# A change to a kernel

A Trainium2 kernel in raw Bass. Each change is traced through the code before it is run; then its result is given, and at the end why.

## The inputs

From the reference program:

~~~python
kernel_name = 'mk_flamingo_gated_d4_seqx_r8_6d53f1'
~~~

The reference program's inputs, by name, type and shape:

~~~text
x: float32 [16, 256, 128]
ctx_1024: float32 [16, 64, 128]
mask_Bx1xSxS2_ik1: int32 [16, 1, 256, 64]
g_xattn: float32 [4]
g_ffn: float32 [4]
L0_xattn_WQ: float32 [16, 128, 64]
L0_xattn_WK: float32 [16, 128, 64]
L0_xattn_WV: float32 [16, 128, 64]
L0_xattn_WO: float32 [1024, 128]
L0_ffn_weight: float32 [128, 128]
L0_ffn_bias: float32 [128]
L0_ffn_delta_w: float32 [128, 4]
L0_ffn_delta_act: float32 [1]
L1_xattn_Wv: float32 [8, 8]
L1_xattn_Wk: float32 [8, 8]
L1_xattn_Wq: float32 [8, 8]
L1_ffn_proj: float32 [128, 16]
L1_ffn_C1: float32 [16, 64]
L1_ffn_Win1: float32 [129, 64]
L1_ffn_Wout1: float32 [512, 64]
L1_ffn_C2: float32 [16, 64]
L1_ffn_Win2: float32 [513, 64]
L1_ffn_Wout2: float32 [128, 64]
L2_xattn_w_sim: float32 [384]
L2_xattn_b_sim: float32 [1]
L2_xattn_W_qv: float32 [512, 128]
L2_xattn_b_qv: float32 [128]
L2_ffn_input_ids: int32 [2, 64]
L2_ffn_gate_w: float32 [16, 128]
L2_ffn_gate_b: float32 [16]
L2_ffn_w13: float32 [16, 128, 128]
L2_ffn_w2: float32 [16, 128, 64]
L2_ffn_w13_s: float32 [128, 128]
L2_ffn_w2_s: float32 [128, 64]
L3_xattn_Wq: float32 [128, 128]
L3_xattn_bq: float32 [128]
L3_xattn_Wk: float32 [128, 128]
L3_xattn_bk: float32 [128]
L3_xattn_Wv: float32 [128, 128]
L3_xattn_bv: float32 [128]
L3_xattn_Wp: float32 [128, 128]
L3_xattn_bp: float32 [128]
L3_ffn_Wg: float32 [128, 8]
L3_ffn_W_in: float32 [8, 128, 512]
L3_ffn_W_out: float32 [8, 256, 128]
~~~

## The kernel

This version passes the check below. Parts that the changes do not touch are left out, as marked.

~~~python
import concourse.bass as bass
from concourse import mybir
from contextlib import ExitStack
class Steps:
    def __init__(self, eng, sem):
        self.eng, self.sem, self.n, self.base = eng, sem, 0, 0
    def __call__(self, ins):
        ins.then_inc(self.sem, 1)
        self.n += 1
        self.eng.wait_ge(self.sem, self.base + self.n)
    def loop(self, start, end, per, body):
        before = self.n
# ... lines 13 to 17 left out
def flamingo_stack(nc, A, out):
    f32, bf16, i32, u32 = mybir.dt.float32, mybir.dt.bfloat16, mybir.dt.int32, mybir.dt.uint32
    ALU, ACT, AX = mybir.AluOpType, mybir.ActivationFunctionType, mybir.AxisListType
    MUL, ADD, SUB, MAX, MIN = ALU.mult, ALU.add, ALU.subtract, ALU.max, ALU.min
    ds = bass.ds
    B, S, D, T = 16, 256, 128, 64
    NT = B * S // 128
    H, HD = 16, D // 16
    TPG = 4
    NG = NT // TPG
    BPG = TPG * 128 // S
    GW = TPG * 128
    HT = H * T
# ... lines 31 to 36 left out
    ROUND = 1.5 * 2 ** 22
    ctx = ExitStack()
    with ctx:
        def sb(name, shape, dt=f32):
            return ctx.enter_context(nc.sbuf_tensor(name, shape, dt))
        def sem(name):
            return ctx.enter_context(nc.semaphore(name))
# ... lines 44 to 47 left out
        stats = sb("stats", [128, NT, 6])
        mean, rstd = sb("mean", [128, NT]), sb("rstd", [128, NT])
        lnt = sb("lnt", [128, 4, NT])
        ctxT = sb("ctxT", [128, B * T])
        big_a, big_b = sb("big_a", [128, B * HT]), sb("big_b", [128, B * HT])
        att = sb("att", [128, 4 * HT])
# ... lines 54 to 56 left out
        xn = sb("xn", [128, 2, TPG, D])
        xnT = sb("xnT", [128, 2, GW])
# ... lines 59 to 63 left out
        tg = sb("tg", [128, 8])
        ident = sb("ident", [128, 128])
        identb = sb("identb", [128, 128], bf16)
        head_of = sb("head_of", [128, H])
# ... lines 68 to 72 left out
        head8 = sb("head8", [128, H // 2])
        causal = sb("causal", [2 * T, 128], bf16)
        ones = sb("ones", [1, 128])
        warm = sb("warm", [1, 8])
        rows = sb("rows", [1, 4, D])
        wblk = sb("wblk", [128, 3, D])
# ... lines 79 to 81 left out
        khat = sb("khat", [128, B * T])
        deltas = sb("deltas", [128, 5])
        qsc = sb("qsc", [128, 3, 16])
        wq0, wq0T = sb("wq0", [128, D]), sb("wq0T", [128, D])
        lg = sb("lg", [128, NT, E1])
        kconst = sb("kconst", [128, 3, E1])
        gateb = sb("gateb", [128, NE2])
# ... lines 89 to 94 stand in the diff
        ln_var, ln_root = sem("ln_var"), sem("ln_root")
        tables_done, pool_set = sem("tables_done"), sem("pool_set")
        kernel0_mm, kernel0_evac = sem("kernel0_mm"), sem("kernel0_evac")
# ... lines 98 to 100 left out
        class Att:
            def __init__(self):
                self.xn, self.xT, self.xT_evac = sem("att_xn"), sem("att_xT"), sem("att_xT_evac")
                self.scores, self.nmax, self.nmT = sem("att_scores"), sem("att_nmax"), sem("att_nmT")
                self.nmT_evac, self.shifted, self.exp = sem("att_nmT_evac"), sem("att_shifted"), sem("att_exp")
                self.v, self.v_evac, self.ready = sem("att_v"), sem("att_v_evac"), sem("att_ready")
                self.pT, self.pT_evac = sem("att_pT"), sem("att_pT_evac")
                self.o, self.o_read, self.normed = sem("att_o"), sem("att_o_read"), sem("att_normed")
        class Narrow:
            def __init__(self):
                self.xn, self.xT, self.xT_evac = sem("n_xn"), sem("n_xT"), sem("n_xT_evac")
# ... lines 112 to 119 left out
        class Front:
            def __init__(self):
                self.xn, self.xT, self.xT_evac = sem("front_xn"), sem("front_xT"), sem("front_xT_evac")
                self.lg, self.lg_evac = sem("front_lg"), sem("front_lg_evac")
        att_sems, narrow = Att(), Narrow()
        front_sems = Front()
# ... lines 126 to 132 stand in the diff
                                                   sem("r_z2"), sem("r_z2s"))
        r_o, r_o_read = sem("r_o"), sem("r_o_read")
        m = type("L2Attention", (), {name: sem(f"m_{name}") for name in (
            "g2", "rb", "rb_evac", "u", "u_evac", "xn", "xT", "xT_evac", "s", "max", "sub", "exp", "normed", "pT", "pT_evac",
# ... lines 137 to 225 left out
        deviation, var3, tmp3 = (lnt[:, k] for k in range(3))
        pr, small3 = scratch(att, 0, 128, NT, NE3 + TOP3), scratch(att, 384, 128, 8, TOP3, NT)
        limits = scratch(att, 896, 128, NE3, NT)
        slot_var, slot_root, slot_tmp, slot_shift = (scratch(att, 1920 + 80 * k, 128, NE3, ST3) for k in range(4))
        mask_int = big_a[:, 0:B * S].bitcast(i32)
        notmask = big_a[:, B * S:B * S * 3 // 2].bitcast(bf16).rearrange("p (b s) -> p b s", b=B)
        pT = att[:, 0:2 * HT].rearrange("p (i c s) -> p i c s", i=4, c=2)
        qT = vals[:, 4:8, :].rearrange("p (n a) d -> p n (a d)", n=2)
# ... lines 234 to 240 stand in the diff
        g1s, g2s, z1s, z2s = (scratch(big_a, 5376 + 512 * k, 128, GW) for k in range(4))
        estats = scratch(big_a, 7424, 128, NT, 6)
        hT = scratch(big_a, 8192, 128, 4, GW)
        block = ctx.enter_context(nc.Block())
        w0 = big_b[:, 0:4 * 16 * 128].rearrange("p (w h d) -> p w h d", w=4, h=H)
        wqT, wkT, wvT, wo = (w0[0:64, k] for k in range(4))
        wqkT = big_b[:, 4 * 2048:5 * 2048].rearrange("p (h d) -> p h d", h=H)
        g0 = big_a[:, :].rearrange("p (b n) -> p b n", b=B)
        g1, g3 = (store[:, 0:B * HT // 2].rearrange("p (b n) -> p b n", b=B) for store in (big_b, big_a))
        @block.sync
        def _(sp):
            for dst, src in ((wkT, "wkT0"), (wqT, "wqT0")):
                sp.dma_start(dst, A[src]).then_inc(dma_wqk, 16)
# ... lines 254 to 259 stand in the diff
            for half in range(2):
                sp.dma_start(causal[T * half:T * half + T, :], A["causal"]).then_inc(dma_const, 16)
                sp.dma_start(negI[64 * half:64 * half + 64, :], A["negI"][:, 0:HT // 2]).then_inc(dma_const, 16)
            for r in range(4):
                for part in range(2):
                    at = 32 * r + 8 * part
# ... lines 266 to 277 stand in the diff
            sp.dma_start(rows3.rearrange("(p a r) c -> p a (r c)", p=128, r=8),
                         blank.rearrange("p r c -> p (r c)").unsqueeze(1).broadcast_to([128, ST3 * NE3 // 8, 8 * W3])
                         ).then_inc(dma_fill, 16)
            sp.dma_start(outs3.rearrange("(p r) d -> p r d", p=128),
                         blank[:, 0, 0:D].unsqueeze(1).broadcast_to([128, TOP3 * NT, D])).then_inc(dma_fill, 16)
            sp.wait_ge(layer_done, 1)
            sp.dma_start(ctxN, A["ctxN"]).then_inc(dma_w[1], 16)
            for half in range(2):
                sp.dma_start(mask_int[64 * half:64 * half + 64, :].rearrange("p (b s) -> p b s", b=B),
                             A["mask"]).then_inc(dma_w[1], 16)
            sp.wait_ge(layer_done, 3)
            for dst, src in ((w_in3, "w_in3"), (w_out3, "w_out3")):
                sp.dma_start(dst, A[src]).then_inc(dma_w[2], 16)
            sp.dma_start(wblk[:, :, :], A["blk3"]).then_inc(dma_blk, 16)
            for g in range(NG):
                sp.wait_ge(e.cT_evac, g + 1)
                sp.dma_start(gates2[g].rearrange("e (t p) -> (e t) p", p=128), cT).then_inc(dma_gates, 16)
                if g > 1:
                    sp.wait_ge(e.act, (NC2 - 1) * (g - 1))
                sp.wait_ge(dma_gates, 16 * (g + 1))
                for chunks, done in ((slice(0, FIRST2), dma_gb_first), (slice(FIRST2, 8), dma_gb[0])) if g == 0 else (
                        (slice(0, 8), dma_gb[g % 2]),):
                    for half in range(2):
                        one = gates2[g].rearrange("(c h) n -> h c n", h=2)[half, chunks]
                        sp.dma_start(gb[64 * half:64 * half + 64, g % 2, chunks],
                                     one.unsqueeze(0).broadcast_to([64] + list(one.shape))).then_inc(done, 16)
            sp.wait_ge(dma_slots, SLOTTED)
            for n in range(2):
                sp.wait_ge(dma_second[n], SLOTTED // 2)
# ... lines 307 to 310 left out
            sp.wait_ge(dma_slots, RETURNED)
            for n in range(5):
                groups = [g for g in range(NG) if RETURN_OF[g] == n]
                columns = slice(groups[0] * GW, (groups[-1] + 1) * GW)
                for k in range(TOP3):
                    rows_k = outs3[k * B * S:(k + 1) * B * S].rearrange("(p t) d -> p (t d)", p=128)
                    sp.dma_start(yt[:, k, columns], rows_k[:, columns]).then_inc(dma_span[n], 16)
            for g in range(NG):
                sp.wait_ge(k3.added, g + 1)
                sp.dma_start(out[:, TPG * g:TPG * g + TPG, :], x[:, TPG * g:TPG * g + TPG, :]).then_inc(dma_x, 16)
            sp.wait_ge(dma_x, 16 + 16 * NG)
        @block.tensor
        def _(pe):
            def fold_layer0():
                pe.wait_ge(dma_wqk, 32)
                for n in range(8):
# ... lines 327 to 329 left out
                    for k in range(4):
                        h = 4 * (n % 4) + k
                        mm = nc.tensor.matmul(bank[n][:, k * 128:(k + 1) * 128], a[:, h], b[:, h],
# ... lines 333 to 343 stand in the diff
                    if b:
                        pe.wait_ge(s.xT_evac, b)
                    for j in range(2):
                        mm = nc.tensor.transpose(bank[6][:, j * 128:(j + 1) * 128], xn[:, 0, j], ident[:, :])
# ... lines 348 to 386 left out
                def weighted(j, half):
                    for c in range(4):
                        k = 4 * half + c
# ... lines 390 to 402 stand in the diff
                        first_tile(b + 1)
                        score(b + 1, 1, 0)
# ... lines 405 to 427 left out
            def narrow_attention(L, s, G, down2=None):
# ... lines 429 to 431 left out
                def to_features(b):
                    pe.wait_ge(s.xn, t0 + b + 1)
# ... lines 434 to 445 left out
                def queries(b):
                    pe.wait_ge(s.xT_evac, t0 + b + 1)
                    dst = bank[7][:, S:2 * S] if b < 2 else bank[6][:, 0:S]
                    nc.tensor.matmul(dst, wblk[:, 1], xnT[:, b % 2, 0:S], start=True, stop=True).then_inc(s.q, 1)
# ... lines 450 to 610 left out
                def layer3():
                    last = NC2 * NG - LAG
# ... lines 613 to 657 left out
                    ranks(NB3 - 1, bank[3][:, 384:456])
                if wide:
# ... lines 660 to 672 stand in the diff
                for n in range(2):
                    nc.tensor.matmul(bank[3 + n][0:96, :], w2x.rearrange("p k e -> p (k e)"), ctxT[:, n * 512:(n + 1) * 512],
# ... lines 675 to 686 left out
            def quantised_ffn():
                pe.wait_ge(weights_ready, 2)
                nc.tensor.transpose(bank[2][:, 0:128], wq0[:, :], ident[:, :]).then_inc(kernel0_mm, 1)
# ... lines 690 to 695 left out
                def turn(g, first=False, last=False):
# ... lines 697 to 699 left out
                    for j in range(TPG):
                        dst = bank[1][:, j * 128:(j + 1) * 128]
                        nc.tensor.matmul(dst, xnT[:, 0, j * 128:(j + 1) * 128], wq0T[:, :], start=True, stop=False)
                        mm = nc.tensor.matmul(dst, ones[:, :], rows[:, ROW_L0], start=False, stop=True)
                    mm.then_inc(q_o, 1)
# ... lines 705 to 711 stand in the diff
                turn(NG - 1, last=True)
            def mumoe(features_s, similarities):
# ... lines 714 to 718 left out
                def features(g):
                    if g in (0, 1, 2):
                        pe.wait_ge(front_sems.xn, g + 1)
# ... lines 722 to 927 left out
                    pe.wait_ge(front_sems.xn, F2S["xn"] + g + 1)
# ... lines 929 to 988 left out
            def experts3():
# ... lines 990 to 1024 left out
                for q in range(1, len(chunks)):
                    if q + 1 < len(chunks):
                        features(q + 1)
                    up(q)
# ... lines 1029 to 1038 stand in the diff
            pe.wait_ge(g_built, B)
            narrow_attention(1, narrow, g1)
            pe.wait_ge(layer_done, 3)
# ... lines 1042 to 1053 left out
        def _(act):
            def fold_weights():
                for n in range(0, 8, 2):
                    act.wait_ge(kernel0_mm, n + 1)
                    act.wait_ge(kernel0_evac, n)
                    src = bank[n][:, :]
                    if n < 4:
                        nc.scalar.copy(wqkT[:, 4 * n:4 * n + 4], src.rearrange("p (h d) -> p h d", h=4)).then_inc(kernel0_evac, 1)
                    else:
                        m = 2 * (n - 4)
                        for par in range(2):
# ... lines 1065 to 1079 stand in the diff
                        t = 2 * b + j
                        ins = nc.scalar.activation(xn[:, 0, j], x[:, t], ACT.Identity, bias=lnt[:, 2, t:t + 1],
                                                   scale=rstd[:, t:t + 1])
                    ins.then_inc(s.xn, 1)
                def feature_evac(b):
                    act.wait_ge(s.xT, b + 1)
                    nc.scalar.copy(xnT[:, 0, 0:S], bank[6][:, 0:S]).then_inc(s.xT_evac, 1)
                def maxima_evac(b):
                    act.wait_ge(s.nmT, b + 1)
                    nc.scalar.copy(msplitT[:, 0:128], bank[6][:, S:S + 64].bitcast(bf16)).then_inc(s.nmT_evac, 1)
                def exponentials(b):
                    act.wait_ge(s.shifted, b + 1)
                    for j in range(2):
                        for h in range(2):
                            nc.scalar.activation(probs[:, j, h * 512:(h + 1) * 512], bank[2 * j + h][:, :],
                                                 ACT.Exp, scale=scale).then_inc(s.exp, 1)
                def turned_evac(b, k):
# ... lines 1097 to 1112 stand in the diff
                            .then_inc(s.v_evac, 1)
                    if b + 2 < B:
                        norms(b + 2)
# ... lines 1116 to 1123 left out
            def narrow_attention(L, s, scale):
                wide, t0 = L == 3, 0 if L == 1 else B
                def feature_evac(b):
                    act.wait_ge(s.xT, t0 + b + 1)
                    nc.scalar.copy(xnT[:, b % 2, 0:S], bank[7 if wide and b < 2 else 6][:, 0:S]).then_inc(s.xT_evac, 1)
# ... lines 1129 to 1132 left out
                def maxima_evac(b):
                    act.wait_ge(s.nmT, t0 + b + 1)
                    nmT = bank[4][:, 0:128] if wide else bank[6][:, S:S + 128]
                    nc.scalar.copy(msplitT[:, :], nmT.bitcast(bf16)).then_inc(s.nmT_evac, 1)
                def exponentials(b):
                    act.wait_ge(s.shifted, t0 + b + 1)
                    for half in range(2):
                        nc.scalar.activation(pT[:, 2 * half:2 * half + 2].rearrange("p i c s -> p (i c s)"),
                                             psum[:, 1024 * half:1024 * (half + 1)], ACT.Exp, scale=scale).then_inc(s.exp, 1)
                def output_evac(b):
                    act.wait_ge(s.o, t0 + b + 1)
                    nc.scalar.copy(oF.rearrange("p c s -> p (c s)"), bank[7]).then_inc(s.o_evac, 1)
                def turned_evac(b):
                    act.wait_ge(s.yT, b + 1)
                    if b and b < B - 1:
                        nc.scalar.copy(xnT[:, :, S:2 * S], bank[6].rearrange("p (n s) -> p n s", n=2)).then_inc(s.yT_evac, 1)
                    else:
                        nc.scalar.copy(xnT[:, 1, S:2 * S], bank[6][:, S:2 * S]).then_inc(s.yT_evac, 1)
                def added_features():
                    act.wait_ge(front_sems.xT, F3S["xT"] + 1)
                    nc.scalar.copy(xnT[:, 0, S:2 * S], bank[1][:, 0:S]).then_inc(front_sems.xT_evac, 1)
                def last_features():
                    act.wait_ge(front_sems.xT, F3S["xT"] + 2)
                    nc.scalar.copy(xnT[:, 0, 0:S], bank[0][:, 0:S]).then_inc(front_sems.xT_evac, 1)
# ... lines 1157 to 1176 left out
                if wide:
                    added_features()
                    turned_evac(B - 1)
# ... lines 1180 to 1194 stand in the diff
                    nc.scalar.activation(rb[:, n * 512:(n + 1) * 512], bank[3 + n][0:96, :], ACT.Identity,
                                         bias=colb[0:96, COL_BSIM:COL_BSIM + 1]).then_inc(m.rb_evac, 1)
                for n in range(4):
                    act.wait_ge(m.u, n + 1)
                    nc.scalar.copy(u2[:, 4 * n:4 * n + 4], bank[(5, 6, 7, 3)[n]][0:T, :].rearrange("p (b d) -> p b d", b=4)) \
                        .then_inc(m.u_evac, 1)
            def quantised_ffn():
                act.wait_ge(kernel0_mm, 8 + 2 * H + 1)
                nc.scalar.copy(wq0T[:, :], bank[2][:, 0:128]).then_inc(kernel0_evac, 1)
                similarity_tables()
                with act.Fori(0, NG) as g:
                    act.wait_ge(q_xT, g + 1)
                    nc.scalar.copy(xnT[:, 0], bank[0][:, :]).then_inc(q_xT_evac, 1)
            def mumoe(first_similar):
                def gate_evac(g):
                    act.wait_ge(r_aT, g + 1)
                    nc.scalar.copy(aT, bank[0][0:48, :]).then_inc(r_aT_evac, 1)
                def rank_gates(g, k):
                    act.wait_ge(r_g, g + 1)
                    nc.scalar.copy((g1s, g2s)[k], bank[1 + k][:, :]).then_inc(r_g_evac, 1)
# ... lines 1215 to 1222 left out
                def delta_roots(q):
                    tiles = slice(q * NT // 4, (q + 1) * NT // 4)
                    act.wait_ge(ent_delta, q + 1)
                    nc.scalar.activation(et2[:, tiles], et1[:, tiles], ACT.Sqrt).then_inc(ent_sqrt, 1)
# ... lines 1227 to 1290 left out
            def experts2():
                def features(g):
                    act.wait_ge(front_sems.xT, F2S["xT"] + g + 1)
                    nc.scalar.copy(xnT_all[:, g * GW:(g + 1) * GW], bank[7][:, :]).then_inc(front_sems.xT_evac, 1)
# ... lines 1295 to 1298 left out
                def gate_evac(g):
# ... lines 1300 to 1302 left out
                    nc.scalar.copy(cT, bank[7][0:64, 0:128]).then_inc(e.cT_evac, 1)
# ... lines 1304 to 1321 left out
            def experts3():
# ... lines 1323 to 1330 left out
                def features(q):
# ... lines 1332 to 1335 left out
                    nc.scalar.copy(xsT[:, q % 2, 0:w], bank[0][:, 0:w]).then_inc(m.xT_evac, 1)
# ... lines 1337 to 1355 left out
                for g in range(NG):
                    act.wait_ge(dma_span[RETURN_OF[g]], 16 + 16 * TOP3)
                    for k in (0, 1) if g in SCALED_GROUPS else (1,):
                        for t in range(TPG * g, TPG * g + TPG):
                            row = yt[:, k, t * D:(t + 1) * D]
# ... lines 1361 to 1378 stand in the diff
            quantised_ffn()
            narrow_attention(1, narrow, D ** -0.5)
            act.wait_ge(layer_done, 3)
            ln_roots(2)
# ... lines 1383 to 1385 left out
            narrow_attention(3, narrow, HD ** -0.5)
            experts3()
        @block.gpsimd
        def _(pool):
            step = Steps(pool, pool_step)
            def spread_keys(G):
                with pool.Fori(0, B) as b:
                    nc.gpsimd.tensor_tensor(G[:, ds(b, 1), :].rearrange("p a (h t) -> p (a h) t", h=H // 2),
                                            khat[:, ds(b * T, T)].unsqueeze(1).broadcast_to([128, H // 2, T]),
                                            head8[:, :].unsqueeze(2).broadcast_to([128, H // 2, T]), MUL).then_inc(g_built, 1)
# ... lines 1396 to 1398 left out
            def attention_norms(n, s):
# ... lines 1400 to 1402 left out
                for b in range(B):
# ... lines 1404 to 1412 left out
                    ins.then_inc(s.xn, 1)
                    if n == 1 and b == 1:
                        masks(MASKED_FIRST, B)
                    if n == 2:
                        pool.wait_ge(s.xn, t0 + b + 1)
# ... lines 1418 to 1424 left out
            def quantised_ffn():
                with pool.Fori(0, NG) as g:
                    pool.wait_ge(q_rounded, g + 1)
                    blocks = [xn[:, k].rearrange("p j (n k) -> p (j n) k", k=32) for k in range(2)]
# ... lines 1429 to 1484 left out
            def similarity_norms():
                pool.wait_ge(stats_ready, 4)
                pool.wait_ge(front_sems.xT, NG)
                for g in range(NG):
# ... lines 1489 to 1495 left out
                    ins.then_inc(m.xn, 1)
            def norms_and_keys():
                def norms(g):
# ... lines 1499 to 1503 left out
                    ins.then_inc(front_sems.xn, 1)
                def keys(b):
                    nc.gpsimd.tensor_tensor(g3[:, b].rearrange("p (h t) -> p h t", h=H // 2),
                                            khat[:, b * T:(b + 1) * T].unsqueeze(1).broadcast_to([128, H // 2, T]),
                                            head8[:, :].unsqueeze(2).broadcast_to([128, H // 2, T]), MUL).then_inc(g_built, 1)
# ... lines 1509 to 1513 left out
                pool.wait_ge(keys_evac, 7)
# ... lines 1515 to 1543 left out
            def from_slots():
                q = 0
                for ex in range(NE3):
                    for i in range(ST3):
# ... lines 1548 to 1550 left out
                        if i % TPG == 0:
                            pool.wait_ge(k3.numbered, LOAD_OF[q - 1] + 1)
                        nc.gpsimd.indirect_dma_start(
# ... lines 1554 to 1560 stand in the diff
            pool.wait_ge(layer_done, 1)
            similarity_keys()
            quantised_ffn()
# ... lines 1564 to 1578 left out
        def _(dve):
            step = Steps(dve, dve_step)
            tensor_scalar, tensor_tensor, stt = (nc.vector.tensor_scalar, nc.vector.tensor_tensor,
# ... lines 1582 to 1584 left out
            def fold_weights():
                for n in range(1, 8, 2):
                    dve.wait_ge(kernel0_mm, n + 1)
                    dve.wait_ge(kernel0_evac, n)
                    src = bank[n][:, :]
                    if n < 4:
                        nc.vector.tensor_copy(wqkT[:, 4 * n:4 * n + 4], src.rearrange("p (h d) -> p h d", h=4)).then_inc(kernel0_evac, 1)
                    else:
                        m = 2 * (n - 4)
                        for par in range(2):
# ... lines 1595 to 1611 stand in the diff
                step(stt(t, t, -0.5, v, MUL, MUL))
                step(stt(dst, t, 1.5, r, ADD, MUL))
            def ln_statistics(n):
                me, ve, mo, vo = (stats[:, :, k] for k in (1, 2, 4, 5))
                step(tensor_tensor(lnt[:, 0], me, mo, SUB))
                step(tensor_tensor(mean[:, :], me, mo, ADD))
                step(tensor_scalar(mean[:, :], mean[:, :], 0.5, None, MUL))
                step(tensor_tensor(lnt[:, 1], ve, vo, ADD))
# ... lines 1620 to 1626 stand in the diff
                step(tensor_tensor(lnt[:, 0, tiles], me, mo, SUB))
                step(tensor_tensor(mean[:, tiles], me, mo, ADD))
                step(tensor_scalar(mean[:, tiles], mean[:, tiles], 0.5, None, MUL))
                step(tensor_tensor(lnt[:, 1, tiles], ve, vo, ADD))
                step(stt(lnt[:, 2, tiles], lnt[:, 0, tiles], 0.25, lnt[:, 0, tiles], MUL, MUL))
            def first_root(tiles):
                v, r = lnt[:, 3, tiles], rstd[:, tiles]
                step(stt(v, lnt[:, 1, tiles], 1.0 / D, lnt[:, 2, tiles], MUL, ADD))
                step(tensor_scalar(v, v, LN_EPS, None, ADD))
                step(tensor_scalar(r.bitcast(i32), v.bitcast(i32), -0.5, float(0x5f3759df), MUL, ADD))
            def better_root(tiles):
                v, r, w = lnt[:, 3, tiles], rstd[:, tiles], lnt[:, 0, tiles]
                step(tensor_tensor(w, r, r, MUL))
                step(stt(w, w, -0.5, v, MUL, MUL))
                step(stt(r, w, 1.5, r, ADD, MUL))
            def norm(dst, t):
                return tensor_scalar(dst, x[:, t], mean[:, ds(t, 1)], rstd[:, ds(t, 1)], SUB, MUL)
            def residual(n, t, o, out_read, count, tiles=1, statistics=True):
                view = x[:, ds(t, tiles), :]
                gate = tg[:, n // 2 + 4 * (n % 2):n // 2 + 4 * (n % 2) + 1]
                stt(view, o.rearrange("p (j d) -> p j d", d=D), gate, view, MUL, ADD).then_inc(out_read, 1)
                dve.wait_ge(out_read, count)
                if statistics:
                    token_statistics(t, tiles)
            def token_statistics(t, tiles):
# ... lines 1652 to 1657 stand in the diff
                        dve.wait_ge(s.scores, 2 * b + j + 1)
                        ins = nc.vector.tensor_reduce(nmax[:, j], psum[:, 1024 * j:1024 * (j + 1)].rearrange(
                            "p (h t) -> p h t", t=T), AX.X, MAX, negate=True)
                    step(ins)
                def split(b):
# ... lines 1663 to 1665 left out
                    tensor_tensor(parts[:, :, 8:16], both, parts[:, :, 0:8], SUB).then_inc(s.nmax, 1)
                def normalised(b, j):
                    p = probs[:, j].rearrange("p (h t) -> p h t", t=T)
                    dve.wait_ge(s.exp, 4 * b + 2 * j + 2)
                    step(nc.vector.tensor_reduce(rsum[:, j, 0:H], p, AX.X, ADD))
# ... lines 1671 to 1680 stand in the diff
                    if b:
                        token_statistics(2 * b - 2, 2)
# ... lines 1683 to 1689 left out
            def narrow_attention(L, s, last_output):
# ... lines 1691 to 1693 left out
                def maxima(b, j):
                    dve.wait_ge(s.nat, 2 * t0 + 2 * b + j + 1)
                    nc.vector.tensor_reduce(nmax[:, j], psum[:, 2048:3072].rearrange("p (h t) -> p h t", t=T),
                                            AX.X, MAX, negate=True).then_inc(s.free, 1)
                def split(b):
# ... lines 1699 to 1702 left out
                    tensor_tensor(parts[:, :, 4:8], both, parts[:, :, 0:4], SUB).then_inc(s.split, 1)
# ... lines 1704 to 1717 left out
                def output(b):
# ... lines 1719 to 1722 left out
                    tensor_tensor(y.rearrange("p j (k a d) -> p (j k) a d", a=2, d=HD), o[:, :, :, 0:HD],
                                  sums.unsqueeze(3).broadcast_to([128, 16, 2, HD]), MUL).then_inc(s.y, 1)
# ... lines 1725 to 1817 left out
                def layer3():
# ... lines 1819 to 1824 left out
                    for b in range(B):
# ... lines 1826 to 1845 left out
                        if b == 0:
                            token_statistics(SETTLED, TPG)
                            nc.vector.drain().then_inc(layer_done, 1)
# ... lines 1849 to 1851 left out
                        if b == 2:
                            better_root(rest)
                            better_root(rest)
                            nc.vector.drain().then_inc(stats_ready, 1)
# ... lines 1856 to 1879 left out
                    slots(NB3 - 1)
                if wide:
# ... lines 1882 to 1912 stand in the diff
                        dve.wait_ge(weights_ready, 2)
                    else:
                        dve.wait_ge(q_done, g)
                    for j in range(TPG):
                        ins = norm(xn[:, 0, j], TPG * g + j)
# ... lines 1918 to 1920 left out
                    quantise(xn[:, 1].rearrange("p j d -> p (j d)"), xn[:, 0].rearrange("p j d -> p (j d)"), 16,
                             deltas[:, 4:5]).then_inc(q_rounded, 1)
# ... lines 1923 to 1931 left out
                step(nc.vector.drain())
# ... lines 1933 to 1936 left out
                nc.vector.drain().then_inc(stats_ready, 1)
                return output
            class Entmax:
# ... lines 1940 to 1971 left out
                def deltas(self):
# ... lines 1973 to 2271 left out
            def experts3():
                chunks = [(ex, i, min(TPG, ST3 - i)) for ex in range(NE3) for i in range(0, ST3, TPG)]
                def roots(n):
# ... lines 2275 to 2283 left out
                    else:
                        stt(of(slot_shift), of(xs)[:, :, :, MEAN], -1.0, of(slot_root), MUL, MUL).then_inc(k3.root, 1)
                    stt(of(numbers3), of(second), float(B * S), of(xs)[:, :, :, ID], MUL, ADD).then_inc(k3.numbered, 1)
# ... lines 2287 to 2309 left out
                for g in range(NG):
# ... lines 2311 to 2315 left out
                    else:
                        for t in range(TPG * g, TPG * g + TPG):
                            ins = stt(x[:, t], yt[:, 0, t * D:(t + 1) * D], gate3[:, 0, t:t + 1], x[:, t], MUL, ADD)
                    step(ins)
                    dve.wait_ge(k3.scaled, g + 1)
# ... lines 2321 to 2341 stand in the diff
            ln_statistics(1)
            output0 = quantised_ffn()
            narrow_attention(1, narrow, output0)
            nc.vector.drain().then_inc(layer_done, 1)
            dve.wait_ge(layer_done, 3)
            ln_statistics(2)
            nc.vector.drain().then_inc(stats_ready, 1)
# ... lines 2349 to 2353 left out
def kernel(**inputs):
# ... lines 2355 to 2361 left out
    arrays = {
# ... lines 2363 to 2378 left out
        "deltas": np.concatenate([v["L0_ffn_delta_w"], np.tile(v["L0_ffn_delta_act"][None], (128, 1))], 1),
# ... lines 2380 to 2411 left out
~~~

## The check

Each version is built for the chip and then run in the instruction-level simulator with its race detector on. The run must end, and the outputs must be finite and agree with the reference within bounds. A version can fail by a data race, a semaphore race, a deadlock, NaN or inf, wrong values, a read of memory that it has not written, or a refusal by the build. The simulator fills memory that was never written with NaN and refuses most reads of bytes that still belong to an earlier tile.

## Change 1, to the kernel above

~~~diff
--- before.py
+++ after.py
@@ -89,6 +89,7 @@
         psum = ctx.enter_context(nc.psum_tensor("bank", [128, 8 * 512], f32))
         bank = [psum[:, 512 * i:512 * (i + 1)] for i in range(8)]
         dma_const, dma_x, dma_ctx = sem("dma_const"), sem("dma_x"), sem("dma_ctx")
+        dma_x_first = sem("dma_x_first")
         dma_wqk, dma_wvo = sem("dma_wqk"), sem("dma_wvo")
         dma_blk, dma_late = sem("dma_blk"), sem("dma_late")
         dve_step, pool_step = sem("dve_step"), sem("pool_step")
@@ -126,7 +127,7 @@
         q_done, q_xT, q_xT_evac, q_o, q_o_read = sem("q_done"), sem("q_xT"), sem("q_xT_evac"), sem("q_o"), sem("q_o_read")
         q_rounded = sem("q_rounded")
         keys_mm, keys_evac = sem("keys_mm"), sem("keys_evac")
-        fold_used, weights_ready = sem("fold_used"), sem("weights_ready")
+        weights_ready, key0_evac = sem("weights_ready"), sem("key0_evac")
         ent_delta, ent_sqrt, routed, r_xn = sem("ent_delta"), sem("ent_sqrt"), sem("routed"), sem("r_xn")
         r_a4, r_aT, r_aT_evac, r_g, r_g_evac = sem("r_a4"), sem("r_aT"), sem("r_aT_evac"), sem("r_g"), sem("r_g_evac")
         r_z1, r_z1s, r_h, r_h_evac, r_z2, r_z2s = (sem("r_z1"), sem("r_z1s"), sem("r_h"), sem("r_h_evac"),
@@ -234,7 +235,8 @@
         SETTLED, MASKED_FIRST, FIRST_NORMED, FIRST_SIMILAR = NT - TPG, 6, 3 * TPG, 5 * TPG
         oF = att[:, 2 * HT:2 * HT + 512].rearrange("p (c s) -> p c s", c=2)
         vz = vals[:, 0:4, :].rearrange("p a d -> p (a d)").rearrange("p (n k e) -> p n k e", n=2, k=8)
-        keys_mid = att[:, 0:B * T]
+        keys_mid = (xnT[:, 1], xn[:, 1].rearrange("p j d -> p (j d)"))
+        KEY_BANKS = tuple(range(8)) + (6, 0, 1, 2, 3, 7, 4, 5) + tuple((7, 4, 5)[n % 3] for n in range(H + 4))
         zs, dz, ztmp, s1, s2, et1, et2, scan0 = (scratch(big_a, 512 * k, 128, NT, E1) for k in range(8))
         small = scratch(big_a, 4096, 128, 8, NT)
         a4, aT = scratch(big_a, 4352, 128, TPG, 128), scratch(big_a, 4864, 48, GW)
@@ -254,6 +256,7 @@
             for dst, src in ((wvT, "wvT0"), (wo, "wo0")):
                 sp.dma_start(dst, A[src]).then_inc(dma_wvo, 16)
             sp.dma_start(ctxT[:, :], A["ctxT"]).then_inc(dma_ctx, 16)
+            sp.dma_start(x[:, 0:TPG, :], A["x"][:, 0:TPG, :]).then_inc(dma_x_first, 16)
             for dst, src in ((head_of, "head_of"), (tg, "gates"), (ident, "ident"), (identb, "identb"), (tri, "tri"),
                              (onesb, "onesb")):
                 sp.dma_start(dst[:, :], A[src]).then_inc(dma_const, 16)
@@ -266,12 +269,12 @@
                     sp.dma_start(spread8[at:at + 8, :], A["spread3"][0:8, 0:HT // 2]).then_inc(dma_const, 16)
                     at = 32 * r + 4 * part
                     sp.dma_start(sel[at:at + 4, :], A["spread3"][0:4, 0:4 * T]).then_inc(dma_const, 16)
-            sp.dma_start(x[:, :, :], A["x"]).then_inc(dma_x, 16)
+            sp.dma_start(x[:, TPG:NT, :], A["x"][:, TPG:NT, :]).then_inc(dma_x, 16)
             sp.dma_start(wblk[:, :, :], A["blk1"]).then_inc(dma_blk, 16)
             for k, (dst, src) in enumerate(((deltas, "deltas"), (kconst, "kconst"), (rows, "rows"), (colb, "colb"),
                                             (gateb, "gateb"), (vbias3, "vbias3"), (wq0, "wq0"), (wp3, "wp3"))):
                 sp.dma_start(dst[:], A[src]).then_inc(dma_late, 16)
-            sp.wait_ge(fold_used, 1)
+            sp.wait_ge(key0_evac, 2 * H)
             for dst, src in early:
                 sp.dma_start(dst, src).then_inc(dma_w[0], 16)
             sp.wait_ge(pool_set, 1)
@@ -333,11 +336,21 @@
                                               start=True, stop=True)
                     mm.then_inc(kernel0_mm, 1)
                 pe.wait_ge(dma_ctx, 16)
-                for n in range(2 * H):
-                    pe.wait_ge(kernel0_evac, max(8, n + 1))
-                    mm = nc.tensor.matmul(bank[n % 8][:, :], wqkT[:, n // 2], ctxT[:, (n % 2) * 512:(n % 2 + 1) * 512],
-                                          start=True, stop=True)
-                    mm.then_inc(kernel0_mm, 1)
+            def layer0_key(n):
+                if n < 8:
+                    pe.wait_ge(kernel0_evac, n + 1)
+                else:
+                    pe.wait_ge(key0_evac, max(k for k in range(n) if KEY_BANKS[k] == KEY_BANKS[n]) + 1)
+                nc.tensor.matmul(bank[KEY_BANKS[n]][:, :], wqkT[:, n % H], ctxT[:, n // H * 512:n // H * 512 + 512],
+                                 start=True, stop=True).then_inc(kernel0_mm, 1)
+            def layer1_key(n):
+                pe.wait_ge(weights_ready, 1)
+                pe.wait_ge(key0_evac, min(2 * H - 2 + n, 2 * H))
+                if n >= 2:
+                    pe.wait_ge(keys_evac, n - 1)
+                src = ctxT[:, n * 512:(n + 1) * 512] if n < 2 else keys_mid[n % 2]
+                nc.tensor.matmul(bank[KEY_BANKS[2 * H + n]][:, :], wblk[:, n // 2], src,
+                                 start=True, stop=True).then_inc(keys_mm, 1)
             def attention0(s, G):
                 def to_features(b):
                     pe.wait_ge(s.xn, b + 1)
@@ -390,13 +403,31 @@
                         mm = nc.tensor.matmul(bank[7 - 3 * j][:, 0:128], probsT[:, j, k * 128:(k + 1) * 128], vals[:, k],
                                               start=(k == 0), stop=(k == 7))
                     return mm
+                for n in range(12):
+                    layer0_key(n)
+                pe.wait_ge(dma_const, 26 * 16)
+                pe.wait_ge(key0_evac, 9)
                 to_features(0)
+                for n in range(12, H):
+                    layer0_key(n)
+                pe.wait_ge(key0_evac, H)
                 first_tile(0)
                 score(0, 1, 0)
                 score(0, 1, 1).then_inc(s.scores, 1)
+                for n in range(H, H + 5):
+                    layer0_key(n)
                 to_features(1)
+                for n in range(H + 5, H + 7):
+                    layer0_key(n)
                 maxima_transpose(0)
+                for n in range(H + 7, H + 9):
+                    layer0_key(n)
                 shift(0)
+                for n in range(H + 9, 2 * H):
+                    layer0_key(n)
+                for n in range(4):
+                    layer1_key(n)
+                pe.wait_ge(keys_evac, 4)
                 for b in range(B):
                     values(b)
                     if b + 1 < B:
@@ -660,13 +691,6 @@
                     layer3()
                 else:
                     layer1()
-            def layer1_keys():
-                pe.wait_ge(weights_ready, 1)
-                for n in range(4):
-                    src = (ctxT if n < 2 else keys_mid)[:, (n % 2) * 512:(n % 2 + 1) * 512]
-                    if n >= 2:
-                        pe.wait_ge(keys_evac, n - 1)
-                    nc.tensor.matmul(bank[n][:, :], wblk[:, n // 2], src, start=True, stop=True).then_inc(keys_mm, 1)
             def similarity_tables():
                 pe.wait_ge(dma_w[0], len(early) * 16)
                 pe.wait_ge(m.g2, 1)
@@ -705,7 +729,7 @@
                     if not last:
                         transposes(g + 1)
                 transposes(0)
-                pe.wait_ge(kernel0_evac, 8 + 2 * H + 1)
+                pe.wait_ge(kernel0_evac, 9)
                 turn(0, first=True)
                 with pe.Fori(1, NG - 1) as g:
                     turn(g)
@@ -1029,10 +1053,6 @@
                     down(q - 1)
                 down(len(chunks) - 1)
             fold_layer0()
-            pe.wait_ge(dma_const, 26 * 16)
-            pe.wait_ge(kernel0_evac, 8 + 2 * H)
-            layer1_keys()
-            pe.wait_ge(keys_evac, 4)
             attention0(att_sems, g0)
             pe.wait_ge(layer_done, 1)
             quantised_ffn()
@@ -1065,15 +1085,23 @@
                             cp = nc.scalar.copy(wvo[:, par, m:m + 2],
                                                 src.rearrange("p (c q d) -> p c q d", c=2, q=2)[:, :, par])
                         cp.then_inc(kernel0_evac, 1)
-            def layer0_keys():
-                for n in range(0, 2 * H, 2):
-                    act.wait_ge(kernel0_mm, 8 + n + 1)
-                    act.wait_ge(kernel0_evac, 8 + n)
-                    nc.scalar.copy(g0[:, 8 * (n % 2):8 * (n % 2) + 8, (n // 2) * T:(n // 2 + 1) * T],
-                                   bank[n % 8][:, :].rearrange("p (b t) -> p b t", b=8)).then_inc(kernel0_evac, 1)
+            def layer0_key(n):
+                act.wait_ge(kernel0_mm, 8 + n + 1)
+                nc.scalar.copy(g0[:, 8 * (n // H):8 * (n // H) + 8, (n % H) * T:(n % H + 1) * T],
+                               bank[KEY_BANKS[n]][:, :].rearrange("p (b t) -> p b t", b=8)).then_inc(key0_evac, 1)
+            def layer1_key(n):
+                act.wait_ge(keys_mm, n + 1)
+                nc.scalar.copy(keys_mid[n] if n < 2 else khat[:, (n - 2) * 512:(n - 1) * 512],
+                               bank[KEY_BANKS[2 * H + n]][:, :]).then_inc(keys_evac, 1)
+            def exp2_deltas():
+                act.wait_ge(dma_late, 8 * 16)
+                nc.scalar.activation(deltas[:, :], deltas[:, :], ACT.Tanh, scale=4.0).then_inc(tables_done, 1)
+                act.wait_ge(tables_done, 2)
+                nc.scalar.activation(deltas[:, :], deltas[:, :], ACT.Exp, scale=0.5 * 0.6931471805599453).then_inc(tables_done, 1)
             def attention0(s):
                 scale = 64 ** -0.5
                 def norms(b):
+                    act.wait_ge(s.ready, 1 if 2 * b < TPG else 2)
                     if b:
                         act.wait_ge(s.xT, b)
                     for j in range(2):
@@ -1097,16 +1125,33 @@
                     act.wait_ge(s.pT, 4 * b + k + 1)
                     nc.scalar.copy(probsT[:, k // 2, (k % 2) * 512:(k % 2 + 1) * 512], bank[4 + k % 2][:, :]) \
                         .then_inc(s.pT_evac, 1)
-                nc.scalar.activation(warm[:, 0:1], tg[0:1, 0:1], ACT.Exp)
-                act.wait_ge(s.ready, 1)
+                for n in range(10):
+                    layer0_key(n)
                 norms(0)
+                for n in range(10, 12):
+                    layer0_key(n)
                 feature_evac(0)
+                for n in range(12, H):
+                    layer0_key(n)
                 norms(1)
+                exp2_deltas()
+                for n in range(H, H + 5):
+                    layer0_key(n)
                 act.wait_ge(s.scores, 2)
                 feature_evac(1)
+                for n in range(H + 5, H + 7):
+                    layer0_key(n)
                 maxima_evac(0)
+                for n in range(H + 7, H + 9):
+                    layer0_key(n)
+                exponentials(0)
+                for n in range(H + 9, 2 * H):
+                    layer0_key(n)
+                for n in range(4):
+                    layer1_key(n)
                 for b in range(B):
-                    exponentials(b)
+                    if b:
+                        exponentials(b)
                     for n, r in enumerate((1, 0)):
                         act.wait_ge(s.v, 2 * b + n + 1)
                         nc.scalar.copy(vals[:, 4 * r:4 * r + 4], bank[4 + r][:, :].rearrange("p (c d) -> p c d", c=4)) \
@@ -1180,15 +1225,6 @@
                     last_features()
                     act.wait_ge(k3.softmax, 1)
                     nc.scalar.activation(pr, pr, ACT.Exp).then_inc(k3.softmax, 1)
-            def layer1_keys():
-                for n in range(4):
-                    act.wait_ge(keys_mm, n + 1)
-                    nc.scalar.copy((keys_mid if n < 2 else khat)[:, (n % 2) * 512:(n % 2 + 1) * 512],
-                                   bank[n][:, :]).then_inc(keys_evac, 1)
-            def exp2_deltas():
-                nc.scalar.activation(deltas[:, :], deltas[:, :], ACT.Tanh, scale=4.0).then_inc(tables_done, 1)
-                act.wait_ge(tables_done, 2)
-                nc.scalar.activation(deltas[:, :], deltas[:, :], ACT.Exp, scale=0.5 * 0.6931471805599453).then_inc(tables_done, 1)
             def similarity_tables():
                 for n in range(2):
                     act.wait_ge(m.rb, n + 1)
@@ -1361,18 +1397,12 @@
                             ins = nc.scalar.activation(row, row, ACT.Copy, scale=gate3[:, k, t:t + 1])
                     ins.then_inc(k3.scaled, 1)
             def ln_roots(n):
-                if n > 0:
-                    nc.scalar.activation(warm[:, n:n + 1], ones[0:1, 0:1], ACT.Sqrt)
-                act.wait_ge(ln_var, n + 1)
+                nc.scalar.activation(warm[:, n:n + 1], ones[0:1, 0:1], ACT.Sqrt)
+                act.wait_ge(ln_var, n)
                 nc.scalar.activation(rstd[:, :], lnt[:, 3], ACT.Sqrt).then_inc(ln_root, 1)
             fold_weights()
             act.wait_ge(dma_const, 26 * 16)
             nc.scalar.activation(tg[:, :], tg[:, :], ACT.Tanh).then_inc(tables_done, 1)
-            act.wait_ge(dma_late, 8 * 16)
-            exp2_deltas()
-            layer0_keys()
-            ln_roots(0)
-            layer1_keys()
             attention0(att_sems)
             act.wait_ge(layer_done, 1)
             ln_roots(1)
@@ -1554,7 +1584,6 @@
                             outs3, bass.IndirectOffsetOnAxis(numbers3[:, ex, i:i + 1].bitcast(u32), 0), xs[:, ex, i, 0:D], None,
                             bounds_check=TOP3 * B * S - 1, oob_is_err=False).then_inc(dma_slots, 16)
             pool.wait_ge(dma_const, 26 * 16)
-            pool.wait_ge(fold_used, 1)
             pool.wait_ge(keys_evac, 4)
             blank_rows()
             spread_keys(g1)
@@ -1595,17 +1624,6 @@
                             cp = nc.vector.tensor_copy(wvo[:, par, m:m + 2],
                                                        src.rearrange("p (c q d) -> p c q d", c=2, q=2)[:, :, par])
                         cp.then_inc(kernel0_evac, 1)
-            def layer0_keys():
-                for n in range(1, 2 * H, 2):
-                    dve.wait_ge(kernel0_mm, 8 + n + 1)
-                    dve.wait_ge(kernel0_evac, 8 + n)
-                    nc.vector.tensor_copy(g0[:, 8 * (n % 2):8 * (n % 2) + 8, (n // 2) * T:(n // 2 + 1) * T],
-                                          bank[n % 8][:, :].rearrange("p (b t) -> p b t", b=8)).then_inc(kernel0_evac, 1)
-                    if n == 1:
-                        dve.wait_ge(dma_x, 16)
-                    for t in (n - 1, n):
-                        ins = nc.vector.bn_stats(stats[:, t], x[:, t])
-                step(ins)
             def inverse_root(dst, v, root, r, t):
                 step(nc.vector.reciprocal(r, root))
                 step(tensor_tensor(t, r, r, MUL))
@@ -1620,7 +1638,7 @@
                 step(stt(lnt[:, 2], lnt[:, 0], 0.25, lnt[:, 0], MUL, MUL))
                 step(stt(lnt[:, 3], lnt[:, 1], 1.0 / D, lnt[:, 2], MUL, ADD))
                 tensor_scalar(lnt[:, 3], lnt[:, 3], LN_EPS, None, ADD).then_inc(ln_var, 1)
-                dve.wait_ge(ln_root, n + 1)
+                dve.wait_ge(ln_root, n)
                 inverse_root(rstd[:, :], lnt[:, 3], rstd[:, :], lnt[:, 0], lnt[:, 1])
             def moments_of(tiles):
                 me, ve, mo, vo = (stats[:, tiles, k] for k in (1, 2, 4, 5))
@@ -1652,6 +1670,39 @@
                 for j in range(tiles):
                     nc.vector.bn_stats(stats[:, ds(t + j, 1), :].rearrange("p a k -> p (a k)"),
                                        x[:, ds(t + j, 1), :].rearrange("p a d -> p (a d)"))
+            def quantise(dst, src, nblk, factor):
+                blocks = src.rearrange("p (n k) -> p n k", k=32)
+                amax, scale, inv = (qsc[:, k, 0:nblk] for k in range(3))
+                wide = [128, nblk, 32]
+                step(nc.vector.tensor_reduce(amax, blocks, AX.X, MAX, apply_absolute_value=True))
+                step(tensor_scalar(amax, amax, 1e-30, None, MAX))
+                step(tensor_scalar(amax.bitcast(i32), amax.bitcast(i32), 0x7F800000, None, ALU.bitwise_and))
+                if factor is None:
+                    step(stt(scale, amax, 0.25, deltas[:, 0:nblk], MUL, MUL))
+                else:
+                    step(tensor_scalar(scale, amax, 0.25, factor, MUL, MUL))
+                step(nc.vector.reciprocal(inv, scale))
+                step(tensor_tensor(blocks, blocks, inv.unsqueeze(2).broadcast_to(wide), MUL))
+                step(tensor_scalar(src, src, 6.0, -6.0, MIN, MAX))
+                step(tensor_scalar(dst.bitcast(i32), src.bitcast(i32), 0x7F800000, None, ALU.bitwise_and))
+                step(tensor_scalar(dst, dst, 1.0, ROUND, MAX, MUL))
+                step(tensor_tensor(src, src, dst, ADD))
+                return tensor_tensor(src, src, dst, SUB)
+            def quantised_weights():
+                dve.wait_ge(dma_late, 8 * 16)
+                dve.wait_ge(tables_done, 3)
+                step(nc.vector.tensor_copy(y[:, 0], wq0[:, :]))
+                step(quantise(wq0[:, :], y[:, 0], 4, None))
+                tensor_tensor(wq0[:, :].rearrange("p (n k) -> p n k", k=32), y[:, 0].rearrange("p (n k) -> p n k", k=32),
+                              qsc[:, 1, 0:4].unsqueeze(2).broadcast_to([128, 4, 32]), MUL).then_inc(weights_ready, 1)
+            def block_weights():
+                dve.wait_ge(dma_const, 26 * 16)
+                dve.wait_ge(dma_blk, 16)
+                for k in range(3):
+                    w = wblk[:, k].rearrange("p (h d) -> p h d", h=H)
+                    ins = tensor_tensor(w, w, head_of[:, :].unsqueeze(2).broadcast_to([128, H, HD]), MUL)
+                ins.then_inc(weights_ready, 1)
+                step(tensor_tensor(head8[:, :], head_of[:, 0:H // 2], head_of[:, H // 2:H], ADD))
             def attention0(s):
                 def maxima(b):
                     for j in range(2):
@@ -1671,10 +1722,23 @@
                     step(nc.vector.reciprocal(rsum[:, j, H:2 * H], rsum[:, j, 0:H]))
                     tensor_tensor(p, p, rsum[:, j, H:2 * H].unsqueeze(2).broadcast_to([128, H, T]), MUL) \
                         .then_inc(s.normed, 1)
-                step(stt(lnt[:, 2], mean[:, :], -1.0, rstd[:, :], MUL, MUL))
-                nc.vector.drain().then_inc(s.ready, 1)
+                def first_statistics(tiles):
+                    token_statistics(tiles.start, tiles.stop - tiles.start)
+                    step(nc.vector.drain())
+                    moments_of(tiles)
+                    first_root(tiles)
+                    for _ in range(3):
+                        better_root(tiles)
+                    stt(lnt[:, 2, tiles], mean[:, tiles], -1.0, rstd[:, tiles], MUL, MUL).then_inc(s.ready, 1)
+                dve.wait_ge(dma_x_first, 16)
+                first_statistics(slice(0, TPG))
+                block_weights()
+                dve.wait_ge(dma_x, 16)
+                first_statistics(slice(TPG, NT))
                 maxima(0)
                 split(0)
+                dve.wait_ge(tables_done, 1)
+                quantised_weights()
                 for b in range(B):
                     normalised(b, 0)
                     normalised(b, 1)
@@ -1882,31 +1946,6 @@
                     layer3()
                 else:
                     layer1()
-            def quantise(dst, src, nblk, factor):
-                blocks = src.rearrange("p (n k) -> p n k", k=32)
-                amax, scale, inv = (qsc[:, k, 0:nblk] for k in range(3))
-                wide = [128, nblk, 32]
-                step(nc.vector.tensor_reduce(amax, blocks, AX.X, MAX, apply_absolute_value=True))
-                step(tensor_scalar(amax, amax, 1e-30, None, MAX))
-                step(tensor_scalar(amax.bitcast(i32), amax.bitcast(i32), 0x7F800000, None, ALU.bitwise_and))
-                if factor is None:
-                    step(stt(scale, amax, 0.25, deltas[:, 0:nblk], MUL, MUL))
-                else:
-                    step(tensor_scalar(scale, amax, 0.25, factor, MUL, MUL))
-                step(nc.vector.reciprocal(inv, scale))
-                step(tensor_tensor(blocks, blocks, inv.unsqueeze(2).broadcast_to(wide), MUL))
-                step(tensor_scalar(src, src, 6.0, -6.0, MIN, MAX))
-                step(tensor_scalar(dst.bitcast(i32), src.bitcast(i32), 0x7F800000, None, ALU.bitwise_and))
-                step(tensor_scalar(dst, dst, 1.0, ROUND, MAX, MUL))
-                step(tensor_tensor(src, src, dst, ADD))
-                return tensor_tensor(src, src, dst, SUB)
-            def quantised_weights():
-                dve.wait_ge(dma_late, 8 * 16)
-                dve.wait_ge(tables_done, 3)
-                step(nc.vector.tensor_copy(y[:, 0], wq0[:, :]))
-                step(quantise(wq0[:, :], y[:, 0], 4, None))
-                tensor_tensor(wq0[:, :].rearrange("p (n k) -> p n k", k=32), y[:, 0].rearrange("p (n k) -> p n k", k=32),
-                              qsc[:, 1, 0:4].unsqueeze(2).broadcast_to([128, 4, 32]), MUL).then_inc(weights_ready, 1)
             def quantised_ffn():
                 def group(g, first=False):
                     if first:
@@ -2321,21 +2360,6 @@
                     tensor_tensor(x[:, tiles], yt[:, 1, columns].rearrange("p (j d) -> p j d", d=D), x[:, tiles], ADD
                                   ).then_inc(k3.added, 1)
             fold_weights()
-            dve.wait_ge(dma_const, 26 * 16)
-            dve.wait_ge(dma_blk, 16)
-            for k in range(3):
-                w = wblk[:, k].rearrange("p (h d) -> p h d", h=H)
-                ins = tensor_tensor(w, w, head_of[:, :].unsqueeze(2).broadcast_to([128, H, HD]), MUL)
-            ins.then_inc(weights_ready, 1)
-            step(tensor_tensor(head8[:, :], head_of[:, 0:H // 2], head_of[:, H // 2:H], ADD))
-            quantised_weights()
-            layer0_keys()
-            dve.wait_ge(dma_late, 8 * 16)
-            dve.wait_ge(tables_done, 1)
-            ln_statistics(0)
-            dve.wait_ge(kernel0_evac, 8 + 2 * H)
-            dve.wait_ge(kernel0_mm, 8 + 2 * H)
-            nc.vector.drain().then_inc(fold_used, 1)
             attention0(att_sems)
             nc.vector.drain().then_inc(layer_done, 1)
             dve.wait_ge(layer_done, 1)
~~~

### Trace

1. The diff, hunk by hunk.
 - Semaphores: `dma_x_first` and `key0_evac` added, `fold_used` removed.
 - `keys_mid` moves from `att` to `xnT[:, 1]` and `xn[:, 1]`; `KEY_BANKS` is a new 36-entry bank table.
 - SP: `x` is loaded in two pieces; the `early` loads wait on `key0_evac` instead of `fold_used`.
 - PE: the 32 layer-0 key matmuls and 4 layer-1 key matmuls become `layer0_key`/`layer1_key`, interleaved with attention 0's prologue; the `kernel0_evac` threshold becomes 9.
 - ACT: all key evacuations, `exp2_deltas` inside `attention0`, `ln_roots` thresholds lowered by one.
 - Pool: the `fold_used` wait removed.
 - DVE: `layer0_keys` removed; layer-0 statistics by Newton root in two pieces; `block_weights` and `quantised_weights` run inside `attention0`; `ln_root` threshold lowered.

2. Bank table. H=16, so there are 8+8+20 = 36 entries. Keys 0..7 use banks 0..7; keys 8..15 use 6,0,1,2,3,7,4,5; keys 16..31 cycle 7,4,5; entries 32..35 are 4,5,7,4. `layer1_key(3)` reads index 35, the last. In bounds.

3. First PE trips. Key 0 waits `kernel0_evac` 1, which frees bank 0 and provides heads 0..3 of `wqkT`. Key 4 needs heads 4..7 from fold bank 1 and waits 5. Key 7 waits 8, so keys 8..15 find every head written. Fold increments are chained across ACT and DVE by `wait_ge(kernel0_evac, n)`, so a count names its bank. `dma_ctx` is still waited at the end of `fold_layer0`.

4. Middle and last trips. Key 8 on bank 6 waits `key0_evac` 7 (key 6). Key 12 on bank 3 waits 4; key 13 on bank 7 waits 8; key 16 on bank 7 waits 14 (key 13); key 19 waits 17; key 31 on bank 7 waits 29 (key 28). ACT alone increments `key0_evac`, in key order, so each count is unambiguous. The ACT wait `kernel0_mm >= 8+n+1` matches PE order.

5. Layer-1 keys. n=0 uses bank 4, last held by key 29, waits 30. n=1 uses bank 5, key 30, waits 31. n=2 uses bank 7, key 31, waits 32, plus `keys_evac` 1 for `keys_mid[0]`. n=3 uses bank 4 held by n=0 and waits `keys_evac` 2, which also covers `keys_mid[1]`. Outputs go to `khat[:, 0:512]` and `[:, 512:1024]`, exactly B*T=1024. Both `keys_mid` pieces are 512 columns wide.

6. Does a key disturb attention 0's PSUM? `to_features(0)` writes bank 6 after `key0_evac` 9 (key 8). Scores use banks 0..3 after `key0_evac` 16. Keys 16..31 use only 7,4,5, while features and maxima use 6. `values(0)` on banks 4,5 follows `keys_evac` 4. The printed uses close.

7. `g0` reads. Keys 0..15 fill batches 0..7 from `ctxT[:, 0:512]`, and `score(0)` follows `key0_evac` 16. Keys 16..31 fill batches 8..15, disjoint bytes; `first_tile(1)` onward comes after `keys_evac` 4, which follows all 32 evacuations on ACT.

8. Deadlock walk. ACT evacuates keys 0..9, then `norms(0)` waits `s.ready` 1 from DVE, which needs only `dma_x_first` after the fold. PE has issued keys up to 11, then waits `key0_evac` 9 and `s.xn` 1: both arrive. ACT evacuates 10, 11, copies features 0, evacuates 12..15; PE reaches 16 and scores. `norms(1)` needs `s.xT` 1: present. ACT then needs keys 16..20; key 20 waits 18, reachable within that loop. `feature_evac(1)` needs `s.xT` 2, issued by PE after key 20. Keys 21, 22 need counts 19 and 20. `maxima_evac(0)` needs PE's transpose, which needs DVE `split(0)`. Keys 23, 24 need 21 and 22; `shift(0)` then feeds `exponentials(0)`. PE may issue keys 25..27 at counts 23..25 and waits at key 28 for 26, which ACT reaches after `exponentials(0)`. No cycle.

9. DVE side. `block_weights` waits `dma_const` and `dma_blk`, issued by SP before its `key0_evac` wait. `quantised_weights` waits `tables_done` 3; `exp2_deltas` precedes key 16 on ACT and needs only `dma_late`, also issued earlier. No cycle through SP.

10. Statistics. `first_statistics(0:4)` waits `dma_x_first`; the second waits `dma_x` 16. `token_statistics` is followed by a stepped drain, then `moments_of`, `first_root`, three `better_root`, each stepped. The last write, `lnt[:, 2]`, carries `s.ready`. ACT reads tiles 0..3 at 1 and later tiles at 2 (`2*b < TPG` gives b=0,1). DVE's second pass writes tiles 4 onward: disjoint. Variance plus `LN_EPS` is the formula of `ln_statistics`; three Newton steps reach about fp32 accuracy. SP's final `16 + 16*NG` still counts one initial `dma_x` load.

11. Does Pool read `head8` before it is written? `step(... head8 ...)` comes after the `weights_ready` increment, so that semaphore does not cover it. `fold_used` used to. But DVE's `step` waits for completion before `maxima(0)` and `split(0)`, whose `s.nmax` PE's `maxima_transpose(0)` takes as its input. PE reaches `layer1_key` later, and `keys_evac` 4 follows that. The transpose's wait is in a left-out line, yet its input comes from `split(0)`. Pool is ordered after `head8`.

12. Overwrites once guarded by `fold_used`. Pool writes `big_b` as `g1`, where `wqT`, `wkT`, `wvT` and `wo` live. `keys_evac` 4 follows ACT's waits on `kernel0_mm` 40, so all reads of these by the fold, and all `wqkT` reads, are over. SP's `early` loads wait `key0_evac` 32, giving the same fact; their destinations are left out.

13. `keys_mid` in `xnT[:, 1]` and `xn[:, 1]`: printed attention 0 lines use `xn[:, 0, j]` and `xnT[:, 0, 0:S]` only. The quantised FFN uses slot 1 after layer 0. PE's reads of `keys_mid` end before `keys_evac` 4. Disjoint.

14. `quantised_weights` now uses `y[:, 0]` while attention 0 runs. The declaration of `y` is left out; no printed attention 0 line names it. `deltas` is complete at `tables_done` 3, and `weights_ready` 2 still follows 1 on DVE.

15. Changed counts. `kernel0_evac` is 8 from the fold plus one `wq0T` copy, 9 as waited. `kernel0_mm` reaches 8+32+1 = 41 as ACT waits. `ln_var` and `ln_root` count 1 and 2 for n=1, 2. `tg` is covered by DVE's `tables_done` 1 before any residual.

16. Bank 6 overlap: could `maxima_transpose(0)` write columns from S while ACT's `feature_evac(1)` reads columns 0:S? The Trainium skill says a PE write and ACT read of one bank and quadrant collide even at disjoint columns. The waits inside `maxima_transpose` are left out; keys 21 and 22 now sit between `to_features(1)` and it. Nothing printed shows a fault.

17. Weighing. No printed count, bank or buffer fails. The riskiest new access is Pool's `head8` read without `fold_used`, closed by the chain `split(0)` → `maxima_transpose(0)` → `layer1_key` → `keys_evac` 4. Residual risk lies in the left-out `y`, and in the bank 6 waits. The forecast is a pass.

Verdict before the run: it passes the check (chance of passing: 78 in 100).

### Result

The version passed the check. It also gave the right result on a Trainium2 chip.

## Why change 1 passed

A near version failed with a semaphore race:

~~~text
SemaphoreRace: Activation (I-5659) increments semaphore 115:kernel0_evac from 8 to 9 and is not ordered after PE (I-260)'s wait for it >= 8, which can be met by DVE (I-8289) (incremented it to 8) and also by this update: on hardware the wait may pass after either.
~~~

From that version to this one (the hunks that bear on the fault; 3 others are left out):

~~~diff
--- before.py
+++ after.py
@@ -128,5 +128,5 @@
         q_rounded = sem("q_rounded")
         keys_mm, keys_evac = sem("keys_mm"), sem("keys_evac")
-        weights_ready = sem("weights_ready")
+        weights_ready, key0_evac = sem("weights_ready"), sem("key0_evac")
         ent_delta, ent_sqrt, routed, r_xn = sem("ent_delta"), sem("ent_sqrt"), sem("routed"), sem("r_xn")
         r_a4, r_aT, r_aT_evac, r_g, r_g_evac = sem("r_a4"), sem("r_aT"), sem("r_aT_evac"), sem("r_g"), sem("r_g_evac")
@@ -338,11 +338,13 @@
                 pe.wait_ge(dma_ctx, 16)
             def layer0_key(n):
-                last = max((k for k in range(n) if KEY_BANKS[k] == KEY_BANKS[n]), default=n - 8)
-                pe.wait_ge(kernel0_evac, max(8 + last + 1, n // 4 + 1 if n < H else 0))
+                if n < 8:
+                    pe.wait_ge(kernel0_evac, n + 1)
+                else:
+                    pe.wait_ge(key0_evac, max(k for k in range(n) if KEY_BANKS[k] == KEY_BANKS[n]) + 1)
                 nc.tensor.matmul(bank[KEY_BANKS[n]][:, :], wqkT[:, n % H], ctxT[:, n // H * 512:n // H * 512 + 512],
                                  start=True, stop=True).then_inc(kernel0_mm, 1)
             def layer1_key(n):
                 pe.wait_ge(weights_ready, 1)
-                pe.wait_ge(kernel0_evac, min(8 + 2 * H - 2 + n, 8 + 2 * H))
+                pe.wait_ge(key0_evac, min(2 * H - 2 + n, 2 * H))
                 if n >= 2:
                     pe.wait_ge(keys_evac, n - 1)
@@ -1087,5 +1089,5 @@
                 act.wait_ge(kernel0_mm, 8 + n + 1)
                 nc.scalar.copy(g0[:, 8 * (n // H):8 * (n // H) + 8, (n % H) * T:(n % H + 1) * T],
-                               bank[KEY_BANKS[n]][:, :].rearrange("p (b t) -> p b t", b=8)).then_inc(kernel0_evac, 1)
+                               bank[KEY_BANKS[n]][:, :].rearrange("p (b t) -> p b t", b=8)).then_inc(key0_evac, 1)
             def layer1_key(n):
                 act.wait_ge(keys_mm, n + 1)
~~~

The tightest place is the handover from the weight fold to the key evacuations. The fold raises `kernel0_evac` to 8 by increments from both ACT and DVE, and PE waits for it with `pe.wait_ge(kernel0_evac, n + 1)`, up to 8 for key 7. ACT goes on to evacuate keys.

In the near version those copies ended in `.then_inc(kernel0_evac, 1)`. Key 0's copy waits only for `kernel0_mm` 9, that is, for key 0's matmul. PE's later waits for up to 8 may still be pending, and nothing makes ACT wait for DVE's increment to 8, so ACT's step from 8 to 9 is ordered neither after a wait that DVE's increment was meant to meet nor after that increment. The message names exactly this: Activation 8 to 9, PE's wait >= 8, DVE's increment to 8.

Here the copies end in `.then_inc(key0_evac, 1)`. `key0_evac` has one incrementing engine, ACT, in key order. `kernel0_evac` next rises at the `wq0T` copy, which waits for `kernel0_mm` 41, an increment PE makes after passing every wait for 8 or less. The rule is this: a wait must not be one that can also be met by a later increment that is ordered neither after the wait nor after the increments that the wait counts.

The trace in hindsight. Steps 3 and 4 reach the deciding fact: counts on `kernel0_evac` stop at 8 for the fold, and "ACT alone increments `key0_evac`, in key order". Step 15 recounts the ninth increment but does not say that its `kernel0_mm` 41 wait orders it after PE's waits.

Step 8's "PE may issue keys 25..27 at counts 23..25 and waits at key 28 for 26" holds on a recount: key 25 shares bank 7 with key 22, so the counts are 23, 24, 25 for 25..27 and 26 for 28.

Steps 11, 12, 14 and 16 rested partly on left-out lines; the pass settles their doubts for the simulator, and the chip run gave the right result.

To carry over. When a change makes evacuations run while another engine still waits on an earlier phase's semaphore, check that each new increment of that semaphore is ordered after those pending waits or after the increments that they count; a separate semaphore for the new phase settles it here.
